# A change to a kernel

A Trainium2 kernel in raw Bass. Each change is traced through the code before it is run; then its result is given, and at the end why.

## The inputs

From the reference program:

~~~python
kernel_name = 'mk_xattn_seq_d4_seqx_r8_47b00c'
~~~

The reference program's inputs, by name, type and shape:

~~~text
x: float32 [16, 56, 256]
ctx_1024: float32 [16, 1500, 128]
pos_1xS: int32 [1, 56]
mask_BxS2_bk0: bool [16, 1500]
mask_BxS_ik0: int32 [16, 56]
L0_xattn_W_mem: float32 [256, 128]
L0_xattn_W_gate: float32 [256, 512]
L0_xattn_b_gate: float32 [256]
L0_xattn_norm_w: float32 [256]
L1_xattn_ln_q_g: float32 [256]
L1_xattn_ln_q_b: float32 [256]
L1_xattn_Wq: float32 [256, 1024]
L1_xattn_Wkv: float32 [128, 2048]
L1_xattn_Wo: float32 [1024, 256]
L1_xattn_attn_gate: float32 [1]
L1_xattn_ln_ff_g: float32 [256]
L1_xattn_ln_ff_b: float32 [256]
L1_xattn_W1: float32 [256, 1024]
L1_xattn_W2: float32 [1024, 256]
L1_xattn_ff_gate: float32 [1]
L2_xattn_ln_in_w: float32 [256]
L2_xattn_ln_post_attn_w: float32 [256]
L2_xattn_ln_post_cross_w: float32 [256]
L2_xattn_v_qkv: float32 [256, 768]
L2_xattn_l_qkv: float32 [256, 768]
L2_xattn_v_dense: float32 [256, 256]
L2_xattn_l_dense: float32 [256, 256]
L2_xattn_cq_w: float32 [256, 128]
L2_xattn_ckv_w: float32 [128, 256]
L2_xattn_cdense_w: float32 [128, 256]
L2_xattn_v_gate: float32 [256, 688]
L2_xattn_v_up: float32 [256, 688]
L2_xattn_v_down: float32 [688, 256]
L2_xattn_l_gate: float32 [256, 688]
L2_xattn_l_up: float32 [256, 688]
L2_xattn_l_down: float32 [688, 256]
L3_xattn_ln_q_g: float32 [256]
L3_xattn_ln_q_b: float32 [256]
L3_xattn_Wq: float32 [256, 1024]
L3_xattn_Wkv: float32 [128, 2048]
L3_xattn_Wo: float32 [1024, 256]
L3_xattn_attn_gate: float32 [1]
L3_xattn_ln_ff_g: float32 [256]
L3_xattn_ln_ff_b: float32 [256]
L3_xattn_W1: float32 [256, 1024]
L3_xattn_W2: float32 [1024, 256]
L3_xattn_ff_gate: float32 [1]
~~~

## The kernel

This version passes the check below. Parts that the changes do not touch are left out, as marked.

~~~python
import numpy as np
import concourse.bass as bass
from concourse import mybir
from concourse.alu_op_type import AluOpType as ALU
from contextlib import ExitStack
F32 = mybir.dt.float32
F32R = mybir.dt.float32r
BF16 = mybir.dt.bfloat16
U8 = mybir.dt.uint8
I32 = mybir.dt.int32
ACT = mybir.ActivationFunctionType
AX = mybir.AxisListType
B, S, D, C, KEYS = 16, 56, 256, 128, 1500
PAD = 64
NT = B * PAD // 128
HEADS = 16
HQ = HEADS * S
RT = HQ // 128
KP, KT = 125, 12
CH = 3
CHK = KEYS // CH
DH = 64
INNER = HEADS * DH
FF = 4 * D
HD2, CHD = 16, 8
II = 688
IT = [(i, min(128, II - i)) for i in range(0, II, 128)]
VECTORS = [f"L{l}_{n}" for l in (1, 3) for n in ("ln_q_g", "ln_q_b", "ln_ff_g", "ln_ff_b")] + [
    "L2_ln_in_w", "L2_ln_post_attn_w", "L2_ln_post_cross_w"]
BIG = 3.3895313892515355e38
# ... lines 31 to 38 stand in the diff
        self.sem, self.n = sem, 0
    def step(self, by=1):
        self.n += by
        return self.sem, self.n
class Passed:
    def __init__(self, e):
        self.e, self.most = e, {}
    def wait_ge(self, sem, value):
        if value > self.most.get(sem.name, 0):
            self.most[sem.name] = value
            self.e.wait_ge(sem, value)
# ... lines 50 to 58 left out
def tokens(arr, k, half):
    return arr[:, k, :].rearrange("p (b q) -> p b q", b=B)[:, HALF * half:HALF * half + HALF, 0:S]
def real(ap):
    return ap.rearrange("p (b q) -> p b q", q=S)
def build(nc, io, out):
    with ExitStack() as ctx:
        def sem(name):
            return ctx.enter_context(nc.semaphore(name))
        def sbuf(name, width, dt=F32, scope=ctx):
            return scope.enter_context(nc.sbuf_tensor(name, [128, width], dt))[:, :]
        psum = [ctx.enter_context(nc.psum_tensor(f"bank{i}", [128, 512], F32)) for i in range(8)]
# ... lines 70 to 77 stand in the diff
        vecs = sbuf("vectors", 2 * len(VECTORS))
        gates = sbuf("gates", 4)
        mv = sbuf("stats", NT * 6).rearrange("p (t s) -> p t s", t=NT)
        mean_var = sbuf("mean_var", NT * 2).rearrange("p (t s) -> p t s", t=NT)
        st = sbuf("row_stats", 8 * NT).rearrange("p (a t) -> p a t", t=NT)
        expert = sbuf("expert", 2 * NT).rearrange("p (a t) -> p a t", t=NT)
        rope = sbuf("rope", 2 * HD2)
        causal = sbuf("causal", S)
        head8 = sbuf("head8", HEADS)
        head16 = sbuf("head16", 8)
        mx = sbuf("row_max", 4 * 8).rearrange("p (a c) -> p a c", a=4)
        self_st = sbuf("self_stats", 2 * 3 * 16).rearrange("p (i k c) -> p i k c", i=2, k=3)
        dense = ExitStack()
        XT = sbuf("x_T", 4 * B * PAD, scope=dense).rearrange("p (k n) -> p k n", k=4)
        A = sbuf("area", 12 * B * PAD, scope=dense)
        W = sbuf("weights", 10240, scope=dense)
        small = sbuf("small", 640, scope=dense)
        dense.close()
# ... lines 96 to 107 stand in the diff
        def vec(name, k):
            c = 2 * VECTORS.index(name) + k
            return vecs[:, c:c + 1]
        def head_queries(half, h):
            return QO[:, HALF * half:HALF * half + HALF, S * h:S * h + S]
        l0_p_T = [A[:, i * 3072:(i + 1) * 3072].rearrange("p (k c) -> p k c", k=KT) for i in range(2)]
        l0_scores = [A[:, 6144 + i * KEYS:6144 + (i + 1) * KEYS] for i in range(2)]
        l0_zeros = A[:, 9144:9144 + KEYS]
        L0W = W[:, 8192:10240]
        w_mem = L0W[:, 0:2 * C].rearrange("p (k c) -> p k c", k=2)
# ... lines 118 to 121 left out
        x0T = XT[:, 0:2, :].rearrange("p k (b q) -> p k b q", b=B)
        kt0 = [QO_flat[:, i * KEYS:(i + 1) * KEYS] for i in range(4)]
        kn0 = [QO_flat[:, 4 * KEYS + i * KT * C:4 * KEYS + (i + 1) * KT * C] for i in range(4)]
        at0 = 4 * KEYS + 4 * KT * C
        q0T_flat = QO_flat[:, at0:at0 + B * PAD]
        q0T = q0T_flat.rearrange("p (b q) -> p b q", b=B)
        mcT = QO_flat[:, at0 + B * PAD:at0 + 2 * B * PAD]
        mc_nat = A[:, 0:2048].rearrange("p (t d) -> p t d", t=NT)
        fused = A[:, 2048:4096].rearrange("p (t d) -> p t d", t=NT)
        junk = A[:, 4096:4352]
        XN = A[:, 8192:12288].rearrange("p (k t d) -> p k t d", k=2, t=NT)
        g_wq, g_wkT = w3(0, 2, INNER), w3(2048, 8, C)
        g_wo, g_w1, g_w2 = w3(4096, 8, D), w3(6144, 2, FF), w3(8192, 8, D)
        qT = A[:, 0:8 * B * S].rearrange("p (j n) -> p j n", j=8)
        aoT = A[:, 0:8 * B * PAD].rearrange("p (j n) -> p j n", j=8)
# ... lines 137 to 141 left out
        wcq, wckT, wcv, wcd = w3(8960, 2, C), W[:, 9216:9344], value_w[:, 0:C], value_w[:, C:C + D]
# ... lines 143 to 155 left out
        cqT = A[:, 0:B * S]
        WM = A[:, 1024:3072].rearrange("p (h c) -> p h c", h=HEADS)
        CV_flat = A[:, 0:HEADS * (C + CHD)]
        CV = A[:, 0:HEADS * C].rearrange("p (h c) -> p h c", h=HEADS)
        cx_flat = A[:, 3072:3072 + B * PAD]
        cxT = cx_flat.rearrange("p (k n) -> p k n", k=1)
        HT = A.rearrange("p (x n) -> p x n", x=12)
        s_join = sem("s_join")
        s_w = {n: sem(f"s_w_{n}") for n in ("l0", "l0b", "l1a", "l1b", "l2q", "l2t", "l2a", "l2b", "l3a", "l3b")}
        s_const, s_out = sem("s_const"), sem("s_out")
        s_zeroed = sem("s_zeroed")
        s_made, s_emptied_act, s_emptied_dve = sem("s_made"), sem("s_emptied_act"), sem("s_emptied_dve")
        prod = Products(s_made, {"act": s_emptied_act, "dve": s_emptied_dve})
# ... lines 169 to 181 stand in the diff
        s_types = sem("s_types")
        s_flags, s_rope, s_rot, s_rot_sum = sem("s_flags"), sem("s_rope"), sem("s_rotated"), sem("s_rotated_sum")
        s_sq, s_ssc, s_s1, s_se = (sem(f"s_self_{n}") for n in ("q", "scores", "shifted", "exp"))
        s_s2, s_stp, s_scp, s_scx, s_sco = (
            sem(f"s_self_{n}") for n in ("normed", "transposed", "copied", "sums", "out"))
        s_ctx, s_wm, s_cv, s_silu = sem("s_ctx_split"), sem("s_wm"), sem("s_cv"), sem("s_silu")
        def join(e, on, n):
            e.drain().then_inc(s_join, 1)
            on.wait_ge(s_join, ENGINES * n)
# ... lines 191 to 196 left out
        class Norm:
            def __init__(self, kind, masked, first=None):
                self.kind, self.masked = kind, masked
                self.g = self.bias = None
                if first is None:
                    self.bn = [stat_steps.step() for _ in range(NT)] if kind == "layer" else None
                    self.stat = [stat_steps.step() for _ in range(NT)]
# ... lines 204 to 206 left out
                self.mask = [row_steps.step() for _ in range(2)] if masked else []
                self.rows = [[row_steps.step() for _ in range(NT)]]
                if masked:
                    self.rows.append([row_act_steps.step() for _ in range(NT)])
                self.parts = {}
            def transposes(self, who):
                for m in range(2 if self.masked else 1):
                    for h in range(2):
                        for k in range(2):
                            self.parts[m, h, k] = prod.take(who)
# ... lines 217 to 221 left out
        q0_prod = [prod.take(either()) for _ in range(2)]
# ... lines 223 to 271 left out
        J = {"q0": 1, "l0": 2, "fused": 3, "l1q": 4, "l1": 5, "l1ff": 6, "flags": 7, "qkv": 8, "self": 9,
             "l2q": 10, "l2": 11, "l2post": 12, "mlp": 13, "l3q": 14, "l3": 15, "l3ff": 16}
# ... lines 274 to 286 left out
        def dve_rows(e, on, n):
            on.wait_ge(*n.stat[NT - 1])
            src, eps, scale = ((mean_var[:, :, 1], 1e-5, 1.0) if n.kind == "layer"
                               else (st[:, 3, :], 1e-6, 1.0 / D))
            e.tensor_scalar(st[:, 0, :], src, scale, eps, ALU.mult, ALU.add).then_inc(s_row, 1)
# ... lines 292 to 294 left out
            if n.masked:
                for m in range(2):
                    e.tensor_tensor(st[:, 4 + m, :], st[:, 2, :], expert[:, m, :], ALU.mult).then_inc(s_row, 1)
                on.wait_ge(*n.mask[0])
# ... lines 299 to 306 left out
        def dve_norm_out(e, on, n):
            for (m, h, k), i in n.parts.items():
                on.wait_ge(*prod.made[i])
                e.tensor_scalar(XT[:, 2 * m + k, 512 * h:512 * h + 512], bank(i)[:, :], vec(n.g, k), None,
                                ALU.mult).then_inc(s_emptied_dve, 1)
# ... lines 312 to 314 left out
        def act_masked_rows(e, on, n):
            on.wait_ge(*n.mask[1])
# ... lines 317 to 326 left out
        def dve_stats(e, on, n, t):
# ... lines 328 to 331 left out
            else:
                e.tensor_tensor_reduce(
                    out=XN[:, 1, t, :], in0=X[:, t, :], in1=X[:, t, :], scale=1.0, scalar=0.0,
                    op0=ALU.mult, op1=ALU.add, accum_out=st[:, 3, t:t + 1]).then_inc(s_stat, 1)
# ... lines 336 to 347 left out
        def empty(e, on, i, me, dst, src, scale):
# ... lines 349 to 351 left out
            if me == "act":
                e.activation(dst, src, ACT.Copy, scale=scale).then_inc(s_emptied_act, 1)
            else:
                e.tensor_scalar(dst, src, scale, None, ALU.mult).then_inc(s_emptied_dve, 1)
# ... lines 356 to 373 left out
        ctx_rows = io["ctx"].rearrange("b (p k) c -> b p (k c)", p=KP)
        def sp_l0_keysT(e, on):
            for b in range(B):
                if b >= 4:
                    on.wait_ge(s_sc, 3 * ((b - 4) // 2 + 1))
                e.dma_start(kt0[b % 4], io["ctxT"][b]).then_inc(s_l0_kt[b % 4], 16)
        def act_l0_keys(e, on, u):
            for b in (2 * u, 2 * u + 1):
                if u >= 2:
                    on.wait_ge(s_pv, u - 1)
                for lo, hi in ((0, 112), (112, KP)):
                    e.dma_start(kn0[b % 4][lo:hi, :], ctx_rows[b, lo:hi, :]).then_inc(s_l0_kn[b % 4], 16)
        def pe_l0(e, on):
            for s in range(L0U + 2):
# ... lines 388 to 396 left out
                if s >= 2:
# ... lines 398 to 400 left out
                    on.wait_ge(s_ov, u - 1)
# ... lines 402 to 409 left out
                    x.then_inc(s_pv, 1)
# ... lines 411 to 423 left out
        def l0_evacuate(e, on, u, c, done):
            on.wait_ge(s_tr, 3 * u + c + 1)
            on.wait_ge(s_pv, u - 1)
            dst = l0_p_T[u % 2][0:KP, 4 * c:4 * c + 4, 0:128]
            src = psum[3 + c][0:KP, :].rearrange("p (k r) -> p k r", k=4)
# ... lines 429 to 444 left out
        def dve_l0(e, on):
            for s in range(L0U + 2):
                if s < L0U:
                    for c in range(CH):
# ... lines 449 to 451 left out
                        e.tensor_tensor_reduce(
                            out=l0_scores[s % 2][:, c * CHK:(c + 1) * CHK], in0=psum[c][:, 0:CHK],
                            in1=l0_zeros[:, c * CHK:(c + 1) * CHK], scale=1.0, scalar=-BIG,
                            op0=ALU.add, op1=ALU.max, accum_out=mx[:, s % 2, c:c + 1]).then_inc(s_mx, 1)
# ... lines 456 to 458 left out
                if s >= 2:
                    u = s - 2
                    on.wait_ge(s_pv, u + 1)
                    e.tensor_copy(mcT[:, 128 * u:128 * u + 128], psum[6 + u % 2][:, 0:128]).then_inc(s_ov, 1)
                if s < L0U:
# ... lines 464 to 466 left out
                    e.tensor_scalar(l0_scores[s % 2], l0_scores[s % 2], mx[:, s % 2, 5:6], None,
                                    ALU.mult).then_inc(s_l0_norm, 1)
# ... lines 469 to 473 left out
        def sp_l0_gate(e, on):
            on.wait_ge(s_join, ENGINES * J["l0"])
            w = s_w["l0b"]
            e.dma_start(w_memT, io["W_memT"]).then_inc(w, 16)
            e.dma_start(w_gateT, io["W_gateT"].rearrange("(k p) n -> p k n", p=128)).then_inc(w, 16)
            e.dma_start(b_gate, io["b_gate"].to_broadcast([128, D])).then_inc(w, 16)
            e.dma_start(norm_w, io["norm_w"].to_broadcast([128, D])).then_inc(w, 16)
            e.dma_start(X, io["x"]).then_inc(w, 16)
            e.dma_start(vecs, io["vectors"]).then_inc(s_const, 16)
            e.dma_start(gates, io["gates"].to_broadcast([128, 4])).then_inc(s_const, 16)
# ... lines 484 to 501 left out
        def act_l0_gate(e, on):
# ... lines 503 to 506 left out
            for t, i in enumerate(gate_prod):
                on.wait_ge(*prod.emptied[i])
                e.activation(fused[:, t, :], fused[:, t, :], ACT.Sigmoid).then_inc(s_sig, 1)
            act_root(e, on, l0_var)
            join(e, on, J["fused"])
        def pool_l0_gate(e, on):
            on.wait_ge(s_w["l0b"], 80)
            for t in range(NT):
                on.wait_ge(*prod.emptied[mc_prod[t]])
                on.wait_ge(s_sig, t + 1)
                e.tensor_tensor(fused[:, t, :], fused[:, t, :], mc_nat[:, t, :], ALU.mult).then_inc(s_fuse, 1)
                on.wait_ge(s_fuse, 2 * t + 1)
                e.tensor_tensor(fused[:, t, :], fused[:, t, :], X[:, t, :], ALU.add).then_inc(s_fuse, 1)
            join(e, on, J["fused"])
        def dve_l0_gate(e, on):
# ... lines 522 to 524 left out
            def square_sums(t):
# ... lines 526 to 528 left out
                e.tensor_tensor_reduce(
                    out=junk, in0=fused[:, t, :], in1=fused[:, t, :], scale=1.0, scalar=0.0,
                    op0=ALU.mult, op1=ALU.add, accum_out=st[:, 3, t:t + 1]).then_inc(s_stat, 1)
            for t, i in enumerate(gate_prod):
                on.wait_ge(*prod.made[i])
                e.tensor_tensor(fused[:, t, :], bank(i)[:, 0:D], b_gate, ALU.add).then_inc(s_emptied_dve, 1)
# ... lines 535 to 538 left out
            e.tensor_scalar(st[:, 0, :], st[:, 3, :], 1.0 / D, 1e-6, ALU.mult, ALU.add).then_inc(s_row, 1)
# ... lines 540 to 542 left out
            for t in range(NT):
                e.scalar_tensor_tensor(X[:, t, :], fused[:, t, :], st[:, 2, t:t + 1], norm_w, ALU.mult,
                                       ALU.mult).then_inc(s_row, 1)
# ... lines 546 to 548 left out
        def sp_gated_a(e, on, l):
            w = s_w[f"l{l}a"]
            e.dma_start(g_wq, io[f"L{l}_Wq"].rearrange("(k p) n -> p k n", p=128)).then_inc(w, 16)
            e.dma_start(g_wkT, io[f"L{l}_WkT"].rearrange("(k p) n -> p k n", p=128)).then_inc(w, 16)
            e.dma_start(value_w, io[f"L{l}_Wkv"][:, INNER:2 * INNER]).then_inc(w, 16)
        def sp_gated_b(e, on, l):
            w = s_w[f"l{l}b"]
            e.dma_start(g_wo, io[f"L{l}_Wo"].rearrange("(k p) n -> p k n", p=128)).then_inc(w, 16)
            e.dma_start(g_w1, io[f"L{l}_W1"].rearrange("(k p) n -> p k n", p=128)).then_inc(w, 16)
            e.dma_start(g_w2, io[f"L{l}_W2"].rearrange("(k p) n -> p k n", p=128)).then_inc(w, 16)
# ... lines 559 to 600 left out
        class Cross:
            def __init__(self, n, masked):
                self.n, self.masked = n, masked
                self.u0, self.g0, self.b0 = n * U, n * G, n * B
                self.masks = sum(1 for x in (True, False, True)[:n] if x) * B
                self.zeros = sum(1 for x in (True, False, True)[:n] if not x)
            def scores(self, u, c):
                return s_sc, 3 * (L0U + self.u0 + u) + c + 1
# ... lines 609 to 618 left out
            def high(self, u, c):
                return s_eh, 3 * (self.u0 + u) + c + 1
            def low(self, u, c):
                return s_el, 3 * (self.u0 + u) + c + 1
            def spread(self, g):
                return s_sp, self.g0 + g + 1
            def inverse(self, g):
# ... lines 626 to 639 stand in the diff
                return s_mb, self.masks + self.zeros + (b if self.masked else 0) + 1
            def first(self, k):
                return s_fl, 7 * self.n + k + 1
            def first_high(self, k):
                return s_fh, 7 * self.n + k + 1
            def keysT(self, b, c):
                return s_kt, 2 * (self.n * (B - 1) * CH + (b - 1) * CH + c + 1)
            def keys(self, b, c):
                return s_kn, 2 * (self.n * (B - 1) * CH + (b - 1) * CH + c + 1)
            def q(self, g):
# ... lines 650 to 684 stand in the diff
                    on.wait_ge(*layers[x.n - 1].mask(B - 1))
                else:
                    on.wait_ge(*layers[0].mask(B - 1))
# ... lines 688 to 698 stand in the diff
                    if u:
                        on.wait_ge(*x.maxima(u - 1, c))
                    cols = slice(c * CHK, (c + 1) * CHK)
                    for n, (i, j) in enumerate(((0, 0), (0, 1), (1, 0))):
                        m = e.matmul(psum[c][:, 0:CHK], QSs[i][g % 2][:, lo:lo + 128],
                                     KTs[j][b % 2][:, cols], start=(n == 0), stop=(n == 2))
# ... lines 705 to 720 stand in the diff
                on.wait_ge(*x.exp(u))
                for c in range(CH):
                    if u:
                        on.wait_ge(*x.low(u - 1, c))
                    for k in range(4):
                        m = e.transpose(psum[3 + c][0:KP, 128 * k:128 * k + 128],
                                        SB[u % 2][:, (4 * c + k) * KP:(4 * c + k + 1) * KP], ident)
                    m.then_inc(s_tr, 1)
            def spread(g):
                us = units_of(g)
                if g >= 2:
                    on.wait_ge(*x.o_out(g - 2))
                for i, u in enumerate(us):
                    on.wait_ge(*x.recip(u))
                    m = e.transpose(psum[6 + g % 2][:, 128 * i:128 * i + 128],
                                    mx[:, u % 4, 5:6].to_broadcast([128, 128]), ident)
                m.then_inc(s_sp, 1)
            for s in range(U + 3):
                if s < U:
                    scores(s)
                for g, part, of in work_of(s):
                    sums(g, part, of)
                if 1 <= s <= U:
                    transposes(s - 1)
                    if units_of(group_of(s - 1))[-1] == s - 1:
                        spread(group_of(s - 1))
        def act_cross(e, on, x):
            def first_high(k, dst, src, sem, value):
                on.wait_ge(sem, value)
# ... lines 750 to 767 stand in the diff
                        on.wait_ge(*x.transposed(u, c))
                        e.copy(PTs[0][g % 2][0:KP, 4 * c:4 * c + 4, lo:lo + 128],
                               psum[3 + c][0:KP, :].rearrange("p (k r) -> p k r", k=4)).then_inc(s_eh, 1)
                    if units_of(g)[-1] == u:
                        n = 128 * len(units_of(g))
                        on.wait_ge(*x.spread(g))
                        if g >= 2:
                            on.wait_ge(*x.o_out(g - 2))
                        e.copy(inverse[g % 2][:, 0:n], psum[6 + g % 2][:, 0:n]).then_inc(s_in, 1)
                if s < U:
                    on.wait_ge(*x.negmax(s))
                    e.activation(SB[s % 2], SB[s % 2], ACT.Exp, bias=mx[:, s % 4, 3:4],
                                 accum_out=mx[:, s % 4, 4:5]).then_inc(s_ex, 1)
        def dve_cross(e, on, x):
            def first_low(k, dst, src, high):
                on.wait_ge(*x.first_high(k))
# ... lines 784 to 796 stand in the diff
                on.wait_ge(*x.mask(b))
                if u >= 2:
                    on.wait_ge(*x.transposed(u - 2, 2))
                    on.wait_ge(*x.exp(u - 2))
                for c in range(CH):
                    on.wait_ge(*x.scores(u, c))
                    e.tensor_tensor_reduce(
                        out=SB[u % 2][:, c * CHK:(c + 1) * CHK], in0=psum[c][:, 0:CHK],
                        in1=mb[:, c * CHK:(c + 1) * CHK], scale=1.0, scalar=-BIG,
                        op0=ALU.add, op1=ALU.max, accum_out=mx[:, u % 4, c:c + 1]).then_inc(s_mx, 1)
                on.wait_ge(*x.maxima(u, 2))
                e.tensor_reduce(mx[:, u % 4, 3:4], mx[:, u % 4, 0:3], AX.X, ALU.max, negate=True).then_inc(s_nx, 1)
            def o_out(g):
# ... lines 810 to 825 stand in the diff
                u = s - 1
                if 0 <= u < U:
                    on.wait_ge(*x.exp(u))
                    if u >= 4:
                        on.wait_ge(*x.spread(group_of(u - 4)))
                    e.reciprocal(mx[:, u % 4, 5:6], mx[:, u % 4, 4:5]).then_inc(s_rc, 1)
                for g, part, of in work_of(s):
                    if part == of - 1:
# ... lines 834 to 844 stand in the diff
        def pool_cross(e, on, x):
            def cut(high, low, src, sem, value, moving=False):
                if moving:
                    e.tensor_copy(high, src).then_inc(sem, 1)
                else:
                    e.tensor_scalar(high, src, 1.0, 1.0, ALU.mult, ALU.mult).then_inc(sem, 1)
                on.wait_ge(sem, value - 1)
                e.tensor_tensor(low, src, high.bitcast(F32), ALU.subtract).then_inc(sem, 1)
            def keysT(b, c):
                cols = slice(c * CHK, (c + 1) * CHK)
# ... lines 855 to 867 stand in the diff
                if g >= 2:
                    on.wait_ge(*x.scores(units_of(g - 2)[-1], 2))
                cut(QSs[0][g % 2][:, 0:n], QSs[1][g % 2][:, 0:n], QO[:, g // NG, lo:lo + n], *x.q(g), moving=True)
            def mask(b):
                on.wait_ge(*x.mask_loaded(b))
                if b >= 2:
                    on.wait_ge(*x.maxima((b - 1) * RT - 1, 2))
                e.tensor_scalar(MB[b % 2], mask_raw, -1.0, BIG, ALU.add, ALU.mult).then_inc(s_mb, 1)
            if not x.masked:
                e.memset(MB[0], 0.0).then_inc(s_mb, 1)
            else:
# ... lines 879 to 891 stand in the diff
            wb = s_w[f"l{g.l}b"]
            for (j, half), i in g.value.items():
                bank_free(on, i)
                for hh in range(2):
                    h = 2 * j + hh
                    x = e.matmul(bank(i)[64 * hh:64 * hh + 64, 0:HALF * S], value_w[:, DH * h:DH * h + DH],
                                 head_queries(half, h), start=True, stop=True)
# ... lines 899 to 903 left out
            for t, i in enumerate(g.wo):
# ... lines 905 to 918 left out
            for t, i in enumerate(g.down):
# ... lines 920 to 943 left out
        def pool_zero_pads(e, k):
            e.memset(A.rearrange("p (x q) -> p x q", q=PAD)[:, 0:k * B, S:PAD], 0.0).then_inc(s_zeroed, 1)
# ... lines 946 to 949 left out
        def sp_experts(e, on):
            for m, n in enumerate("vl"):
                e.dma_start(wqkv[:, 2 * m:2 * m + 2, :],
                            io[f"L2_{n}_qkv"].rearrange("(k p) n -> p k n", p=128)).then_inc(s_w["l2q"], 16)
                e.dma_start(wden[:, 2 * m:2 * m + 2, :],
                            io[f"L2_{n}_dense"].rearrange("(k p) n -> p k n", p=128)).then_inc(s_w["l2q"], 16)
            e.dma_start(types, io["types"]).then_inc(s_types, 16)
            e.dma_start(pos[0:S, :], io["pos"].to_broadcast([S, S])).then_inc(s_types, 16)
            e.dma_start(table[0:S, :], io["rope"]).then_inc(s_types, 16)
            e.dma_start(tidx[0:S, :], io["index"]).then_inc(s_types, 16)
            e.dma_start(head16, io["head16"]).then_inc(s_types, 16)
            e.dma_start(head8, io["head8"]).then_inc(s_types, 16)
            e.dma_start(causal, io["causal"]).then_inc(s_types, 16)
        def sp_l2a(e, on):
            on.wait_ge(s_join, ENGINES * J["l1ff"])
            w = s_w["l2a"]
            e.dma_start(wcq, io["L2_cq_w"].rearrange("(k p) n -> p k n", p=128)).then_inc(w, 16)
            e.dma_start(wckT, io["L2_ckT"]).then_inc(w, 16)
            e.dma_start(wcv, io["L2_ckv_w"][:, C:2 * C]).then_inc(w, 16)
            e.dma_start(wcd, io["L2_cdense_w"]).then_inc(w, 16)
        def dve_flags(e, on):
# ... lines 971 to 973 left out
            e.tensor_tensor(expert[:, 0, :], st[:, 6, :], st[:, 7, :], ALU.mult).then_inc(s_flags, 1)
# ... lines 975 to 999 left out
        def pe_qkv(e, on):
            pe_transposes(e, on, in_norm)
            norm_out(on, in_norm)
            on.wait_ge(s_w["l2q"], 64)
# ... lines 1004 to 1034 left out
        def dve_qkv(e, on):
# ... lines 1036 to 1038 left out
            for t in range(NT):
# ... lines 1040 to 1044 left out
                e.tensor_tensor(rotA[t % 2].rearrange("p (h c) -> p h c", c=HD2), qk, cb, ALU.mult).then_inc(s_rot, 1)
# ... lines 1046 to 1053 left out
        def pool_qkv(e, on):
            for t in range(NT):
                on.wait_ge(s_rot, 2 * t + 2)
                on.wait_ge(*prod.emptied[qk_prod[t]])
                e.tensor_tensor(rotA[t % 2], rotA[t % 2], rotB[t % 2], ALU.add).then_inc(s_rot_sum, 1)
            join(e, on, J["qkv"])
        def pe_self(e, on):
            def scores(i):
                on.wait_ge(s_sq, 4 * i + 4)
                on.wait_ge(s_s1, 4 * (i - 2) + 2)
                for b in range(2):
                    for j in range(8):
                        x = e.matmul(
                            psum[6 * (i % 2) + b][:, 64 * j:64 * j + S],
                            QB[i % 2][:, b, j // 4, 2 * (j % 4):2 * (j % 4) + 2, :].rearrange("p h q -> p (h q)"),
                            QKT[:, 2 + j // 4, 128 * i + 64 * b:128 * i + 64 * b + S], start=True, stop=True)
                x.then_inc(s_ssc, 1)
# ... lines 1071 to 1077 left out
            def sums(i):
                on.wait_ge(s_scp, 2 * i + 2)
                on.wait_ge(s_sco, 2 * i)
                for b in range(2):
                    for h in range(HEADS):
                        x = e.matmul(psum[4 + b][64 * b:64 * b + 64, HD2 * h:HD2 * h + HD2],
                                     ST[64 * b:64 * b + S, h // 2, 64 * (h % 2):64 * (h % 2) + 64],
                                     V[64 * b:64 * b + S, i, HD2 * h:HD2 * h + HD2], start=True, stop=True)
                x.then_inc(s_scx, 1)
# ... lines 1087 to 1097 left out
        def pool_self(e, on):
            for i in range(NT):
                on.wait_ge(s_ssc, i - 1)
                for b in range(2):
                    for k in range(2):
                        e.tensor_tensor(
# ... lines 1104 to 1106 left out
                            ALU.mult).then_inc(s_sq, 1)
# ... lines 1108 to 1112 left out
        def dve_self(e, on):
            def shift(i):
# ... lines 1115 to 1117 left out
                for b in range(2):
                    e.tensor_tensor(
# ... lines 1120 to 1122 left out
                        ALU.add).then_inc(s_s1, 1)
# ... lines 1124 to 1127 left out
            def normalise(i):
                rows = SS[i % 2][:, :, :, 0:S]
                on.wait_ge(s_se, i + 1)
                e.tensor_reduce(self_stat(i, 1), rows, AX.X, ALU.add).then_inc(s_s2, 1)
# ... lines 1132 to 1134 left out
                e.tensor_tensor(rows, rows, self_spread(self_stat(i, 2)), ALU.mult).then_inc(s_s2, 1)
# ... lines 1136 to 1141 left out
        def act_self(e, on):
            def copies(i):
                on.wait_ge(s_stp, i + 1)
                on.wait_ge(s_scx, i)
                for n in range(2):
                    e.copy(ST[:, 4 * n:4 * n + 4, :],
                           psum[2 + n][:, :].rearrange("p (j r) -> p j r", j=4)).then_inc(s_scp, 1)
            def outputs(i):
                on.wait_ge(s_scx, i + 1)
                for b in range(2):
                    e.copy(CN[64 * b:64 * b + 64, i, :], psum[4 + b][64 * b:64 * b + 64, 0:D]).then_inc(s_sco, 1)
# ... lines 1153 to 1193 left out
        def dve_l2q(e, on):
            for m in range(2):
                for t in range(NT):
                    e.tensor_scalar(XN[:, m, t, :], CN[:, t, :], expert[:, m, t:t + 1], None,
                                    ALU.mult).then_inc(s_ctx, 1)
# ... lines 1199 to 1205 left out
            e.tensor_tensor(
                WM, wckT.rearrange("p (o c) -> p o c", o=1).to_broadcast([128, HEADS, C]),
                head8.rearrange("p (h o) -> p h o", o=1).to_broadcast([128, HEADS, C]), ALU.mult).then_inc(s_wm, 1)
# ... lines 1209 to 1221 left out
        def sp_l2b(e, on):
            on.wait_ge(s_join, ENGINES * J["l2"])
            w = s_w["l2b"]
            for m, x in enumerate("vl"):
                for n, name in enumerate(("gate", "up")):
                    at = 4 * m + 2 * n
                    e.dma_start(wgu[:, at:at + 2, :],
                                io[f"L2_{x}_{name}"].rearrange("(k p) n -> p k n", p=128)).then_inc(w, 16)
                e.dma_start(wdown[:, 6 * m:6 * m + 5, :],
                            io[f"L2_{x}_down"][0:640, :].rearrange("(k p) n -> p k n", p=128)).then_inc(w, 16)
                e.dma_start(wdown[0:II - 640, 6 * m + 5, :], io[f"L2_{x}_down"][640:II, :]).then_inc(w, 16)
# ... lines 1233 to 1270 left out
        def pe_mlp(e, on):
# ... lines 1272 to 1284 left out
            for t, i in enumerate(dn_prod):
                bank_free(on, i)
                last = len(IT) - 1
                for m in range(2):
                    for n, (_, rows) in enumerate(IT):
# ... lines 1290 to 1294 left out
        def act_mlp(e, on):
            for m in range(2):
                for n, (i0, rows) in enumerate(IT):
# ... lines 1298 to 1303 left out
        def dve_mlp(e, on):
            for m in range(2):
                for n, (i0, rows) in enumerate(IT):
                    for half in range(2):
# ... lines 1308 to 1311 left out
                        e.tensor_tensor(dst, real(bank(i)[0:rows, 0:HALF * S]), dst,
                                        ALU.mult).then_inc(s_emptied_dve, 1)
            dve_residual(e, on, dn_prod, None, g3.q_norm)
            join(e, on, J["mlp"])
        def sync(e):
            on = Passed(e)
            w = s_w["l0"]
            e.dma_start(w_mem, io["W_mem"].rearrange("(k p) c -> p k c", p=128)).then_inc(w, 16)
            e.dma_start(XT[:, 0:2, :], io["xT"]).then_inc(w, 16)
            e.dma_start(ident, io["ident"]).then_inc(w, 16)
# ... lines 1322 to 1328 stand in the diff
            sp_experts(e, on)
            sp_l2a(e, on)
            sp_cross(e, on, layers[1])
            sp_l2b(e, on)
            on.wait_ge(*prod.made[gu_prod["up", 1, len(IT) - 1, 1]])
            sp_gated_a(e, on, 3)
            sp_cross(e, on, layers[2])
            on.wait_ge(s_join, ENGINES * J["l3"])
            sp_gated_b(e, on, 3)
            on.wait_ge(s_join, ENGINES * J["l3ff"])
# ... lines 1339 to 1341 left out
        def tensor(e):
# ... lines 1343 to 1347 left out
            pe_cross(e, on, layers[0])
# ... lines 1349 to 1354 left out
            pe_cross(e, on, layers[1])
# ... lines 1356 to 1359 left out
            pe_cross(e, on, layers[2])
# ... lines 1361 to 1435 left out
def kernel(**inputs):
# ... lines 1437 to 1439 left out
    key_order = np.arange(KEYS).reshape(KP, KT).T.reshape(-1)
    pad_T = np.zeros((D, B, PAD), np.float32)
    pad_T[:, :, :S] = g["x"].transpose(2, 0, 1)
    types = np.zeros((B, 2, PAD), np.int32)
# ... lines 1444 to 1448 left out
    part = np.arange(128)
    a = {
        "x": natural(g["x"]),
        "xT": np.ascontiguousarray(pad_T.reshape(2, 128, B * PAD).swapaxes(0, 1)),
        "ctx": g["ctx_1024"],
        "ctxT": np.ascontiguousarray(g["ctx_1024"][:, key_order].transpose(0, 2, 1)),
        "mask": np.ascontiguousarray(g["mask_BxS2_bk0"][:, key_order]),
# ... lines 1456 to 1460 left out
        "vectors": np.ascontiguousarray(np.concatenate(
            [g[n.replace("_", "_xattn_", 1)].reshape(2, 128).T for n in VECTORS], axis=1)),
# ... lines 1463 to 1467 left out
        "index": np.arange(S, dtype=np.float32).reshape(S, 1),
        "head16": ((part[:, None] // HD2 == np.arange(8)) * HD2 ** -0.5).astype(np.float32),
        "head8": (part[:, None] // CHD == np.arange(HEADS)).astype(np.float32),
        "causal": np.where(np.arange(S) <= part[:, None] % PAD, 0.0, -BIG).astype(np.float32),
        "L2_ckT": np.ascontiguousarray(g["L2_xattn_ckv_w"][:, :C].T),
    }
    for l in (1, 3):
        for n in ("Wq", "Wkv", "Wo", "W1", "W2"):
            a[f"L{l}_{n}"] = g[f"L{l}_xattn_{n}"]
        a[f"L{l}_WkT"] = np.ascontiguousarray(g[f"L{l}_xattn_Wkv"][:, :INNER].T)
# ... lines 1478 to 1484 stand in the diff
    build(nc, io, out)
    r = run_bass_kernel_spmd(nc, [{f"in_{n}": v for n, v in a.items()}], core_ids=[0])
    o = r.results[0]["out"]
    return np.ascontiguousarray(o.transpose(2, 0, 1, 3).reshape(B, S, D))
~~~

## The check

Each version is built for the chip and then run in the instruction-level simulator with its race detector on. The run must end, and the outputs must be finite and agree with the reference within bounds. A version can fail by a data race, a semaphore race, a deadlock, NaN or inf, wrong values, a read of memory that it has not written, or a refusal by the build. The simulator fills memory that was never written with NaN and refuses most reads of bytes that still belong to an earlier tile.

## Change 1, to the kernel above

~~~diff
--- before.py
+++ after.py
@@ -31,8 +31,10 @@
 HALF = B // 2
 L0U = B // 2
 U = B * RT
-NG = (RT + 1) // 2
+GROUPS = ((0, 2), (2, 2), (4, 3))
+NG = len(GROUPS)
 G = B * NG
+WIDE = 128 * max(n for _, n in GROUPS)
 ENGINES = 4
 class Steps:
     def __init__(self, sem):
@@ -70,8 +72,6 @@
         X = sbuf("x_nat", NT * D).rearrange("p (t d) -> p t d", t=NT)
         QO_flat = sbuf("q_and_o", B * HQ)
         QO = QO_flat.rearrange("p (b r) -> p b r", b=B)
-        kt_raw = sbuf("ctx_T", KEYS)
-        kn_raw = sbuf("ctx_nat", KT * C)
         mask_raw = sbuf("mask_bytes", KEYS, U8)
         value_w = sbuf("value_weights", INNER)
         ident = sbuf("ident", 128)
@@ -96,12 +96,17 @@
         att = ExitStack()
         def parts(name, width):
             return [[sbuf(f"{name}_{part}{i}", width, F32R, scope=att) for i in range(2)]
-                    for part in ("high", "low")]
-        KTs, KNs, QSs = parts("keys_T", KEYS), parts("keys_nat", KT * C), parts("q_stage", 256)
-        PTs = [[x.rearrange("p (k c) -> p k c", k=KT) for x in both] for both in parts("p_T", KT * 256)]
+                    for part in ("low", "high")][::-1]
+        staging = ExitStack()
+        kt_raw = [sbuf(f"ctx_T{i}", KEYS, scope=staging) for i in range(2)]
+        kn_at = [sbuf(f"at_keys_T_high{i}", KEYS, scope=staging) for i in range(2)]
+        kn_raw = [sbuf(f"ctx_nat{i}", KT * C, scope=staging) for i in range(2)]
+        staging.close()
+        KTs, KNs, QSs = parts("keys_T", KEYS), parts("keys_nat", KT * C), parts("q_stage", WIDE)
+        PTs = [[x.rearrange("p (k c) -> p k c", k=KT) for x in both] for both in parts("p_T", KT * WIDE)]
         SB = [sbuf(f"scores{i}", KEYS, scope=att) for i in range(2)]
         MB = [sbuf(f"mask{i}", KEYS, BF16, scope=att) for i in range(2)]
-        inverse = [sbuf(f"inverse{i}", 256, scope=att) for i in range(2)]
+        inverse = [sbuf(f"inverse{i}", WIDE, scope=att) for i in range(2)]
         att.close()
         def w3(lo, k, n):
             return W[:, lo:lo + k * n].rearrange("p (k n) -> p k n", k=k)
@@ -169,13 +174,15 @@
         s_l0_kt = [sem(f"s_l0_keysT{i}") for i in range(4)]
         s_l0_kn = [sem(f"s_l0_keys{i}") for i in range(4)]
         s_l0_norm, s_l0_ea, s_l0_ed = sem("s_l0_normed"), sem("s_l0_evac_act"), sem("s_l0_evac_dve")
-        s_ktl, s_knl, s_ml = sem("s_keysT_loaded"), sem("s_keys_loaded"), sem("s_mask_loaded")
+        s_ktl = [sem(f"s_keysT_loaded{i}") for i in range(2)]
+        s_knl = [sem(f"s_keys_loaded{i}") for i in range(2)]
+        s_ml = sem("s_mask_loaded")
         s_kt, s_kn, s_mb, s_q = sem("s_keysT_cut"), sem("s_keys_cut"), sem("s_mask"), sem("s_q_cut")
         s_fh, s_fl = sem("s_first_high"), sem("s_first_low")
         s_sc, s_mx, s_nx = sem("s_scores"), sem("s_max"), sem("s_negmax")
         s_ex, s_rc = sem("s_exp"), sem("s_recip")
         s_tr, s_eh, s_el = sem("s_transposed"), sem("s_high"), sem("s_low")
-        s_pv, s_os, s_ov = sem("s_sums"), sem("s_o_sum"), sem("s_o_out")
+        s_pv, s_ov = sem("s_sums"), sem("s_o_out")
         s_sp, s_in = sem("s_spread"), sem("s_inverse")
         s_gates, s_sig, s_fuse = sem("s_gates"), sem("s_sigmoid"), sem("s_fuse")
         s_stat, s_row, s_root, s_row_act = sem("s_stats"), sem("s_rows"), sem("s_root"), sem("s_rows_act")
@@ -626,14 +633,12 @@
                 return s_in, self.g0 + g + 1
             def sums(self, g):
                 return s_pv, L0U + self.g0 + g + 1
-            def o_sum(self, b, part):
-                return s_os, 2 * (self.b0 + b) + part + 1
             def o_out(self, g):
                 return s_ov, L0U + self.g0 + g + 1
             def keysT_loaded(self, b):
-                return s_ktl, 16 * (self.b0 + b + 1)
+                return s_ktl[b % 2], 16 * (self.b0 // 2 + b // 2 + 1)
             def keys_loaded(self, b):
-                return s_knl, 32 * (self.b0 + b + 1)
+                return s_knl[b % 2], 32 * (self.b0 // 2 + b // 2 + 1)
             def mask_loaded(self, b):
                 return s_ml, 16 * (self.masks + b + 1)
             def mask(self, b):
@@ -650,35 +655,34 @@
                 return s_q, 2 * (self.n * (G - 1) + g)
         layers = [Cross(0, True), Cross(1, False), Cross(2, True)]
         def units_of(g):
-            b, x = g // NG, g % NG
-            return [b * RT + j for j in (2 * x, 2 * x + 1) if j < RT]
+            first, n = GROUPS[g % NG]
+            return [g // NG * RT + first + j for j in range(n)]
         def group_of(u):
-            return u // RT * NG + (u % RT) // 2
+            return u // RT * NG + sum(1 for first, _ in GROUPS[1:] if u % RT >= first)
+        def column(u):
+            return 128 * (u - units_of(group_of(u))[0])
         def work_of(s):
-            for b in range(max(0, (s - 3) // RT - 1), B):
-                for g in range(b * NG, b * NG + NG):
-                    us = units_of(g)
-                    for n, u in enumerate(us):
-                        if u + 3 == s:
-                            yield g, n, len(us)
+            if 0 <= s - 3 < U:
+                us = units_of(group_of(s - 3))
+                yield group_of(s - 3), us.index(s - 3), len(us)
         FIRST_KT, FIRST_Q, FIRST_KN = (0, 2, 3), 1, (4, 5, 6)
         def sp_cross(e, on, x):
             def keysT(b):
-                if b:
-                    for c in range(CH):
-                        on.wait_ge(*(x.first(FIRST_KT[c]) if b == 1 else x.keysT(b - 1, c)))
-                e.dma_start(kt_raw, io["ctxT"][b]).then_inc(s_ktl, 16)
+                if b >= 2:
+                    on.wait_ge(*x.scores((b - 1) * RT - 1, 2))
+                e.dma_start(kt_raw[b % 2], io["ctxT"][b]).then_inc(s_ktl[b % 2], 16)
             def keys(b):
-                if b:
-                    on.wait_ge(*(x.first(FIRST_KN[2]) if b == 1 else x.keys(b - 1, 2)))
+                if b >= 2:
+                    on.wait_ge(*x.sums((b - 1) * NG - 1))
                 for lo, hi in ((0, 112), (112, KP)):
-                    e.dma_start(kn_raw[lo:hi, :], ctx_rows[b, lo:hi, :]).then_inc(s_knl, 16)
+                    e.dma_start(kn_raw[b % 2][lo:hi, :], ctx_rows[b, lo:hi, :]).then_inc(s_knl[b % 2], 16)
             def mask(b):
                 if x.masked:
                     if b:
                         on.wait_ge(*x.mask(b - 1))
                     e.dma_start(mask_raw, io["mask"][b:b + 1, :].to_broadcast([128, KEYS])).then_inc(s_ml, 16)
             if x.n:
+                on.wait_ge(s_join, ENGINES * J["l3q" if x.n == len(layers) - 1 else "l2q"])
                 on.wait_ge(*layers[x.n - 1].keysT(B - 1, 2))
                 on.wait_ge(*layers[x.n - 1].keys(B - 1, 2))
                 if layers[x.n - 1].masked:
@@ -688,11 +692,11 @@
             keysT(0), keys(0), mask(0)
             keysT(1), mask(1), keys(1)
             for b in range(2, B):
-                keysT(b), keys(b), mask(b)
+                mask(b), keysT(b), keys(b)
         def pe_cross(e, on, x):
             def scores(u):
                 g, b = group_of(u), u // RT
-                lo = 128 * ((u % RT) % 2)
+                lo = column(u)
                 on.wait_ge(*(x.q(g) if g else x.first(FIRST_Q)))
                 for c in range(CH):
                     on.wait_ge(*(x.keysT(b, c) if b else x.first(FIRST_KT[c])))
@@ -705,16 +709,16 @@
                     m.then_inc(s_sc, 1)
             def sums(g, part, of):
                 us, b = units_of(g), g // NG
-                steps = ((0, 0), (0, 1), (1, 0)) if len(us) == 2 else ((0, 0), (1, 0))
+                cols_g = slice(0, 128 * len(us))
                 on.wait_ge(*x.inverse(g))
                 for k in range(KT * part // of, KT * (part + 1) // of):
                     cols = slice(k * C, (k + 1) * C)
                     on.wait_ge(*(x.keys(b, k // 4) if b else x.first(FIRST_KN[k // 4])))
                     on.wait_ge(*x.low(us[-1], k // 4))
-                    for n, (i, j) in enumerate(steps):
-                        m = e.matmul(psum[6 + g % 2][:, 0:256], KNs[i][b % 2][0:KP, cols],
-                                     PTs[j][g % 2][0:KP, k, :], start=(k == 0 and n == 0),
-                                     stop=(k == KT - 1 and n == len(steps) - 1))
+                    for n, (i, j) in enumerate(((0, 0), (0, 1), (1, 0))):
+                        m = e.matmul(psum[6 + g % 2][:, cols_g], KNs[i][b % 2][0:KP, cols],
+                                     PTs[j][g % 2][0:KP, k, cols_g], start=(k == 0 and n == 0),
+                                     stop=(k == KT - 1 and n == 2))
                 if part == of - 1:
                     m.then_inc(s_pv, 1)
             def transposes(u):
@@ -750,18 +754,19 @@
                 e.copy(dst, src).then_inc(s_fh, 1)
             def keysT(c):
                 cols = slice(c * CHK, (c + 1) * CHK)
-                first_high(FIRST_KT[c], KTs[0][0][:, cols], kt_raw[:, cols], *x.keysT_loaded(0))
+                first_high(FIRST_KT[c], KTs[0][0][:, cols], kt_raw[0][:, cols], *x.keysT_loaded(0))
             keysT(0)
-            e.copy(QSs[0][0], QO[:, 0, 0:256]).then_inc(s_fh, 1)
+            e.copy(QSs[0][0][:, 0:256], QO[:, 0, 0:256]).then_inc(s_fh, 1)
             keysT(1), keysT(2)
             for c in range(CH):
                 cols = slice(4 * c * C, 4 * (c + 1) * C)
-                first_high(FIRST_KN[c], KNs[0][0][0:KP, cols], kn_raw[0:KP, cols], *x.keys_loaded(0))
+                first_high(FIRST_KN[c], KNs[0][0][0:KP, cols], kn_raw[0][0:KP, cols],
+                           *x.keys_loaded(0))
             for s in range(U + 1):
                 u = s - 1
                 if u >= 0:
                     g = group_of(u)
-                    lo = 128 * ((u % RT) % 2)
+                    lo = column(u)
                     if g >= 2:
                         on.wait_ge(*x.sums(g - 2))
                     for c in range(CH):
@@ -784,13 +789,14 @@
                 e.tensor_tensor(dst, src, high.bitcast(F32), ALU.subtract).then_inc(s_fl, 1)
             def keysT(c):
                 cols = slice(c * CHK, (c + 1) * CHK)
-                first_low(FIRST_KT[c], KTs[1][0][:, cols], kt_raw[:, cols], KTs[0][0][:, cols])
+                first_low(FIRST_KT[c], KTs[1][0][:, cols], kt_raw[0][:, cols], KTs[0][0][:, cols])
             keysT(0)
-            first_low(FIRST_Q, QSs[1][0], QO[:, 0, 0:256], QSs[0][0])
+            first_low(FIRST_Q, QSs[1][0][:, 0:256], QO[:, 0, 0:256], QSs[0][0][:, 0:256])
             keysT(1), keysT(2)
             for c in range(CH):
                 cols = slice(4 * c * C, 4 * (c + 1) * C)
-                first_low(FIRST_KN[c], KNs[1][0][0:KP, cols], kn_raw[0:KP, cols], KNs[0][0][0:KP, cols])
+                first_low(FIRST_KN[c], KNs[1][0][0:KP, cols], kn_raw[0][0:KP, cols],
+                          KNs[0][0][0:KP, cols])
             def maxima(u):
                 b = u // RT
                 mb = MB[b % 2] if x.masked else MB[0]
@@ -810,16 +816,9 @@
                 us, b = units_of(g), g // NG
                 lo, n = 128 * (us[0] % RT), 128 * len(us)
                 acc = psum[6 + g % 2]
-                src = acc[:, 0:n]
                 on.wait_ge(*x.sums(g))
-                if len(us) == 1:
-                    src = inverse[g % 2][:, 128:256]
-                    e.tensor_copy(src, acc[:, 128:256]).then_inc(s_os, 1)
-                    on.wait_ge(*x.o_sum(b, 0))
-                    e.tensor_tensor(src, acc[:, 0:128], src, ALU.add).then_inc(s_os, 1)
-                    on.wait_ge(*x.o_sum(b, 1))
                 on.wait_ge(*x.inverse(g))
-                e.tensor_tensor(QO[:, b, lo:lo + n], src, inverse[g % 2][:, 0:n], ALU.mult).then_inc(s_ov, 1)
+                e.tensor_tensor(QO[:, b, lo:lo + n], acc[:, 0:n], inverse[g % 2][:, 0:n], ALU.mult).then_inc(s_ov, 1)
             for s in range(U + 3):
                 if s < U:
                     maxima(s)
@@ -834,11 +833,10 @@
                         o_out(g)
                 if 0 <= u < U:
                     g = group_of(u)
-                    lo = 128 * ((u % RT) % 2)
+                    lo = column(u)
                     for c in range(CH):
                         high = PTs[0][g % 2][0:KP, 4 * c:4 * c + 4, lo:lo + 128]
-                        low = (PTs[1][g % 2][0:KP, 4 * c:4 * c + 4, lo:lo + 128] if len(units_of(g)) == 2
-                               else PTs[0][g % 2][0:KP, 4 * c:4 * c + 4, 128:256])
+                        low = PTs[1][g % 2][0:KP, 4 * c:4 * c + 4, lo:lo + 128]
                         on.wait_ge(*x.high(u, c))
                         e.tensor_tensor(low, psum[3 + c][0:KP, :].rearrange("p (k r) -> p k r", k=4),
                                         high.bitcast(F32), ALU.subtract).then_inc(s_el, 1)
@@ -855,13 +853,15 @@
                 on.wait_ge(*x.keysT_loaded(b))
                 if b >= 2:
                     on.wait_ge(*x.scores((b - 1) * RT - 1, 2))
-                cut(KTs[0][b % 2][:, cols], KTs[1][b % 2][:, cols], kt_raw[:, cols], *x.keysT(b, c))
+                cut(KTs[0][b % 2][:, cols], KTs[1][b % 2][:, cols], kt_raw[b % 2][:, cols],
+                    *x.keysT(b, c))
             def keys(b, c):
                 cols = slice(4 * c * C, 4 * (c + 1) * C)
                 on.wait_ge(*x.keys_loaded(b))
                 if b >= 2:
                     on.wait_ge(*x.sums((b - 1) * NG - 1))
-                cut(KNs[0][b % 2][0:KP, cols], KNs[1][b % 2][0:KP, cols], kn_raw[0:KP, cols], *x.keys(b, c))
+                cut(KNs[0][b % 2][0:KP, cols], KNs[1][b % 2][0:KP, cols], kn_raw[b % 2][0:KP, cols],
+                    *x.keys(b, c))
             def q(g):
                 us = units_of(g)
                 lo, n = 128 * (us[0] % RT), 128 * len(us)
@@ -879,13 +879,13 @@
                 mask(0)
             for s in range(U):
                 b, j = s // RT, s % RT
-                if j % 2 == 0 and group_of(s) + 1 < G:
+                if column(s) == 0 and group_of(s) + 1 < G:
                     q(group_of(s) + 1)
                 if b + 1 < B:
-                    if j < CH:
-                        keysT(b + 1, j)
-                    elif j < 2 * CH:
-                        keys(b + 1, j - CH)
+                    if 0 < j <= CH:
+                        keysT(b + 1, j - 1)
+                    elif j > CH:
+                        keys(b + 1, j - CH - 1)
                     elif x.masked:
                         mask(b + 1)
         def pe_gated(e, on, g, after):
@@ -1322,7 +1322,7 @@
             sp_l0_keysT(e, on)
             sp_l0_gate(e, on)
             sp_gated_a(e, on, 1)
-            on.wait_ge(s_join, ENGINES * J["fused"])
+            on.wait_ge(s_join, ENGINES * J["l1q"])
             sp_cross(e, on, layers[0])
             on.wait_ge(s_join, ENGINES * J["l1"])
             sp_gated_b(e, on, 1)
@@ -1478,7 +1478,7 @@
     for n in ("v_qkv", "l_qkv", "v_dense", "l_dense", "cq_w", "ckv_w", "cdense_w", "v_gate", "v_up",
               "v_down", "l_gate", "l_up", "l_down"):
         a[f"L2_{n}"] = g[f"L2_xattn_{n}"]
-    nc = bacc.Bacc("TRN2", target_bir_lowering=False, num_devices=1)
+    nc = bacc.Bacc("TRN2", target_bir_lowering=False, num_devices=1, dynamic_dma_scratch_size=1024)
     io = {n: nc.dram_tensor(f"in_{n}", v.shape, mybir.dt.from_np(v.dtype), kind="ExternalInput").ap()
           for n, v in a.items()}
     out = nc.dram_tensor("out", (2, S, NT, D), F32, kind="ExternalOutput").ap()
~~~

### Trace

1. The hunks, in order:
 - Constants: `GROUPS = ((0, 2), (2, 2), (4, 3))`, NG = 3, G = 48, WIDE = 384.
 - Persistent `kt_raw` and `kn_raw` go.
 - Attention area: `parts` allocates low before high; a closed `staging` stack supplies `kt_raw[2]`, `kn_at[2]`, `kn_raw[2]`; q_stage, p_T and inverse widen to 384.
 - Semaphores: `s_ktl` and `s_knl` split by parity; `s_os` goes.
 - `Cross`: loaded counts by parity; `o_sum` goes.
 - `units_of`, `group_of`, `column`, `work_of` are rewritten.
 - `sp_cross`: waits on scores and sums, adds a join, loads the mask first.
 - `pe_cross`: column offset; sums cover `cols_g`, always three products.
 - `act_cross`, `dve_cross`: raw indices, low parts always in `PTs[1]`, single-unit path removed.
 - `pool_cross`: raw indices; masks at j = 0, keysT at 1..3, keys at 4..6.
 - `sync`: layer 0 waits for `l1q`. `Bacc`: scratch of 1024.

2. Space per partition. RT = 896/128 = 7, NT = 8. Persistent bytes: X 8192, QO 57344, mask 1500, value_w 4096, ident 512, vectors 88, gates 16, statistics 192 + 64 + 256 + 64, rope 128, causal 224, heads 64 + 32, mx 128, self_st 384. The sum is 73284. Attention: keys_T 24000, keys_nat 24576, q_stage 6144, p_T 4·12·384·4 = 73728, scores 12000, masks 6000, inverse 3072. The sum is 149520, more than the dense 109056. The total is 222804. The Trainium skill's SBUF page gives 224 KiB active, 229376 bytes; less a 1024-byte scratch that leaves 228352. About 5.5 KB remain, enough for modest alignment padding of some forty tensors. No space refusal follows from the printed allocations. The printed loads issue from SP and ACT, so no printed DMA needs the software descriptor scratch.

3. Which bytes does staging alias? `for part in ("low", "high")` allocates low0, low1, high0, high1, and `[::-1]` returns high first. `kt_raw[i]` therefore sits on `KTs[1][i]`, `kn_at` spaces over the highs, and `kn_raw[i]` sits on `KNs[1][i]`. The cut copies raw to high, waits `value - 1`, then subtracts high from src into low at the same addresses. It is an elementwise in-place subtraction with equal index order, and the raw value is not needed afterwards. `first_low` on DVE waits for `first_high` of the same columns, so ACT has already read them.

4. Can a reload destroy low parts still in use? `keysT(2)` waits `x.scores((b - 1) * RT - 1, 2)`, which is scores(6, 2), the last reader of batch 0. `keys(2)` waits sums(2), the last group of batch 0. The tensor-engine page states that matmuls complete in program order, so both increments cover the earlier reads. Batch 1 uses the other slot. Before a new layer the join and the previous layer's last cuts stand in front. Layer 0's move to `J["l1q"]` is needed because staging now lies over dense memory; `sp_gated_a` for layer 1 comes before that wait, so that wait holds back no load printed after it that l1q would need.

5. Parity counts: a layer has eight loads per parity, so `16 * (self.b0 // 2 + b // 2 + 1)` gives 16 for b = 0 and 1, 32 for b = 2, and 128 for b = 14. Keys use two DMAs, 32 each. Load b+2 follows scores of batch b, which follow the cut or first copy that waited for load b. Two loads of one slot are not in flight together.

6. Pool order: s = 0 runs q(1), mask(1); s = 1..3 keysT(1, 0..2), with q(2) first at s = 2; s = 4 q(3), keys(1, 0); s = 5, 6 keys(1, 1..2); s = 7 q(4), mask(2). q runs once for each g from 1 to 47, matching `2 * (n * (G - 1) + g)`. SP's mask(2) waits mask(1), made at Pool s = 0; keysT(2) waits scores(6), and Pool wants it only at s = 8. This interleaving contains no cycle by itself.

7. Bank width: `psum[6 + g % 2][:, cols_g]` reaches 384 fp32, under the 512 of one bank. The first product of a group has `start`, covering the same columns as every later one. DVE's `o_out` reads only `acc` from PSUM, with inverse in SBUF, so it keeps one PSUM tensor input. With `o_sum` its increments and both its waits disappear together.

8. PE schedule for a two-unit group. Group 0 holds units 0 and 1. `for s in range(U + 3)` does scores(s), then sums from `work_of(s)`, then transposes(s - 1), then perhaps spread. Unit 1 is transposed at s = 2, and `units_of(group_of(s - 1))[-1] == s - 1` issues spread(0) at the end of s = 2. `work_of(3)` yields (0, 0, 2), so the first sums come at s = 3, after that spread. Group 1, units 2 and 3, has spread(1) at s = 4 and sums from s = 5. Both are sound.

9. Does the three-unit group keep that distance? `GROUPS[2] = (4, 3)` gives units_of(2) = [4, 5, 6]. At s = 7, `us = units_of(group_of(s - 3))` uses unit 4, so work_of(7) yields (2, 0, 3). The PE order in that trip is scores(7), sums(2, 0, 3), transposes(6), spread(2).

10. sums(2, 0, 3) begins with `on.wait_ge(*x.inverse(g))`, for layer 0 s_in ≥ 3. ACT's third increment is the inverse copy for u = 6, placed after `on.wait_ge(*x.spread(g))`, s_sp ≥ 3. The third s_sp increment is `m.then_inc(s_sp, 1)` in spread(2), later in the PE's own stream. The PE waits for ACT, and ACT waits for an instruction queued behind the PE's wait.

11. Could another increment release it? s_in rises once per group; groups 0 and 1 give 2, and in layer 0 `g0` is 0. `Passed` drops only waits already covered by an earlier value, and 3 is new. The next wait in sums is also circular: `on.wait_ge(*x.low(us[-1], k // 4))` needs low(6), made by DVE after high(6), which ACT makes after transposed(6); transposes(6) too stands after sums in trip 7. So the cycle has two independent closures.

12. Does the machine reach trip 7? scores(7) needs q(3), made at Pool s = 4 after scores(3), and keysT(1), made at s = 1..3. Batch-0 sums for groups 0 and 1 take keys from the first copies. Nothing printed stops progress earlier.

13. Ranking: staging aliasing, parity counters, Pool order and bank widths close on the printed lines. The fault is certain on every schedule: in the first batch of layer 0, PE waits for inverse(2) before issuing the spread that produces it. The three-unit group advances its first sums into the very step that still has to transpose its last unit. The forecast is a hang at PE step 7, before any output is written.

Verdict before the run: it deadlocks (chance of passing: 2 in 100).

### Result

The version deadlocked.

~~~text
DeadlockException: Deadlock detected!
simulate(): machine quiescent with 19 timeline(s) still parked — deadlock:
  core 0 I-103: parked on SemWait { wait: SyncWait { sync_type: semaphore, id: 147, ant_name: Some("s_sums"), wait_mode: sem_ge_imm, wait_value: Some(11), wait_reg: None }, receive_overhead_ns: 0 }
  core 0 I-2422: parked on SemWait { wait: SyncWait { sync_type: semaphore, id: 144, ant_name: Some("s_transposed"), wait_mode: sem_ge_imm, wait_value: Some(43), wait_reg: None }, receive_overhead_ns: 8 }
  core 0 I-24828: parked on SemWait { wait: SyncWait { sync_type: semaphore, id: 145, ant_name: Some("s_high"), wait_mode: sem_ge_imm, wait_value: Some(19), wait_reg: None }, receive_overhead_ns: 7 }
  core 0 I-527: parked on SemWait { wait: SyncWait { sync_type: semaphore, id: 139, ant_name: Some("s_scores"), wait_mode: sem_ge_imm, wait_value: Some(51), wait_reg: None }, receive_overhead_ns: 35 }
[cut]
~~~

## Trying a fix

Steps 9 to 11 found it. `s_transposed` 43 is 24 + 18 + 1, unit 6, and `s_high` 19 is unit 6; `s_sums` 11 is group 2. The PE's own wait is cut off. `work_of` must start no sums before last unit + 2.

~~~diff
--- before.py
+++ after.py
@@ -664,6 +664,7 @@
         def work_of(s):
             if 0 <= s - 3 < U:
-                us = units_of(group_of(s - 3))
-                yield group_of(s - 3), us.index(s - 3), len(us)
+                us = units_of(group_of(s - 3))[-2:]
+                if s - 3 in us:
+                    yield group_of(s - 3), us.index(s - 3), len(us)
         FIRST_KT, FIRST_Q, FIRST_KN = (0, 2, 3), 1, (4, 5, 6)
         def sp_cross(e, on, x):
~~~

Every group now has two parts, at last unit + 2 and + 3, so `spread(2)` in trip 7 precedes `sums(2, 0, 2)` in trip 8. `KT` splits into six and six, and `o_out(2)` stays in trip 9, before `spread(4)` in trip 11. `s_pv` still rises once per group, and no space changes. What remains is that most of the reloads into the aliased low parts from batch 2 on, and the later layers, were not reached in the deadlocked run. Chance of passing: 87 in 100.

The patched version passed the check.

The pass confirms that sums may start at last unit + 2, and that the aliased reloads and later layers hold in the simulator; the patched version was not run on a chip. It cures the fault and adds no wait. It gives up the three-part split: group 2's sums take two trips, and trip 7 carries none. Moving the transposes and the spread ahead of the sums in the PE loop is another possible repair; it was not tried. The reading of `s_transposed` 43 rests on the left-out method `transposed`.

## Why change 1 failed

The rule comes from the code and the Trainium skill's tensor-engine page: matmuls stay in program order and only LDWEIGHTS are pulled ahead, so an engine that waits on its own later instruction never proceeds. Before the change no group had more than two units, so its first sums came in trip last unit + 2 or later, after the spread of trip last unit + 1. A chip would hang too (not run): the skill names unsatisfiable semaphore waits as a hang.

The trace in hindsight. The forecast was right, and steps 9 to 11 decided it. ACT likely parked at unit 6's transposes, ahead of the spread wait that step 10 quotes; step 11 covers that route. That the simulation ran as far as this cycle settles the space question of step 2 for the build. The aliasing, parity counts, Pool order and bank widths of steps 3 to 7 stand unchanged in the patched version, whose pass settles them for the simulator. The body of the l1q work, behind step 4, is left out.

To carry over. When the size of a group in a software pipeline changes, recompute in which trip its first consumer part is issued, and check that every instruction of the same in-order engine on which its waits depend, directly or through other engines, is issued earlier.
